# Layer norm, decayed linear attention and routed mixture-of-experts feed-forward, two sequences

A Trainium2 kernel in raw Bass, and a series of changes to it. Each change is traced through the code, then its result is given.

The kernel treats 4096 tokens as 32 chunks of 128, sixteen per sequence, and first normalises and projects them in eight groups of four chunks. High and low fp16 parts of queries and keys pass through the four slots of `parts` to the scratch tensor `qk_scr`, and three bf16 parts of the decay exponents pass through `lbS` to `lb_scr`. Attention step `n = 2 * i + b` then takes a chunk of sequence `b`: the tensor engine forms products, the scalar engine takes exponentials, and the vector engine applies them and updates the state, while expert 0 is computed alongside. Rows are scattered to `xsort`, 38 blocks pass through one of seven routed experts, and the results are gathered and added. Each engine has its own stream ordered by named semaphores, and `Region` lays later tenants over earlier ones, so a wait must separate every old reader from a new writer.

## The inputs

The reference program's inputs, by name, type and shape:

~~~text
L0_attn_x: float32 [2, 2048, 128]
L0_attn_Wq: float32 [128, 128]
L0_attn_Wk: float32 [128, 128]
L0_attn_Wv: float32 [128, 128]
L0_attn_Wo: float32 [128, 128]
L0_attn_Wf: float32 [16, 128]
L0_attn_delta: float32 [16]
L0_attn_norm_weight: float32 [128]
L0_ffn_Wr: float32 [8, 128]
L0_ffn_W1: float32 [8, 512, 128]
L0_ffn_W2: float32 [8, 128, 512]
L0_ffn_W3: float32 [8, 512, 128]
~~~

## The kernel

This version passes the check below. Parts that the changes do not touch are left out, as marked.

~~~python
from contextlib import ExitStack
import numpy as np
import concourse.bass as bass
from concourse import mybir
F32 = mybir.dt.float32
F16 = mybir.dt.float16
BF16 = mybir.dt.bfloat16
I32 = mybir.dt.int32
ALU = mybir.AluOpType
ACT = mybir.ActivationFunctionType
AX_X = mybir.AxisListType.X
P = 128
BATCH, SEQ, D = 2, 2048, 128
TOK = BATCH * SEQ
NCH = TOK // P
CPB = NCH // BATCH
H, HD = 16, 8
SUB = 64
NS = P // SUB
E, FF = 8, 512
FB = FF // P
R = E - 1
GRP = 4
NGRP = NCH // GRP
NBLK = NCH + R - 1
ROW = D + 1
LN_EPS, RMS_EPS = 1e-5, 1e-6
WS = 64.0
QS = 2.0 * WS
OS = QS * QS * WS
BIG = -1.0e30
DROWS = 3 * H + 3 * NS + SUB
NLB, NSEL = 3 * H, 3 * NS
COLS = {}
# ... lines 35 to 40 left out
NCONST = _at
NKEPT = COLS["smask"][1]
# ... lines 43 to 47 left out
    def put(name, v):
        a, b = COLS[name]
        c[:, a:b] = v
# ... lines 51 to 76 left out
    def bits(a):
        return (np.ascontiguousarray(a).view(np.uint32) >> 16).astype(np.uint16)
    return bits(left), bits(right.reshape(DROWS, H * SUB))
def build(nc, x, wqkv, wo, wrf, delta, nw, w13, w2, const, dleft, dright, out,
          qk_scr, lb_scr, xsort, ytok):
    dleft, dright = dleft.bitcast(BF16), dright.bitcast(BF16)
    with ExitStack() as ctx:
        def sb(name, shape, dt=F32):
            return ctx.enter_context(nc.sbuf_tensor(name, shape, dt))
        def sem(name):
            return ctx.enter_context(nc.semaphore(name))
        def wait(eng, s, value):
            if isinstance(value, int) and value <= 0:
                return
            eng.wait_ge(s, value)
        def at(eng, value):
            return value if isinstance(value, int) else eng.snap(value)
        def loop(eng, count, body, peel=1, start=0):
            for i in range(start, start + peel):
                body(i)
            if start + peel < count:
                with eng.Fori(start + peel, count) as i:
                    body(i)
        class Region:
            def __init__(self, name, kib):
                self.tensor, self.at, self.size = sb(name, [P, kib * 256]), 0, kib * 256
            def take(self, shape, dt=F32):
                per = 1 if dt in (F32, I32) else 2
                n = int(np.prod(shape[1:]))
                words = -(-n // per)
                a = self.at
                self.at += words
                assert self.at <= self.size, (self.at, self.size)
                v = self.tensor[0:shape[0], a:a + words]
                if dt != F32:
                    v = v.bitcast(dt)
                names = "abcd"[:len(shape) - 1]
                if len(shape) > 2:
                    v = v.rearrange(f"p ({' '.join(names)}) -> p {' '.join(names)}",
                                    **{k: m for k, m in zip(names[1:], shape[2:])})
                return v
            def again(self, at=0):
                self.at = at
        PS = ctx.enter_context(nc.psum_tensor("PS", [P, 8, 512], F32))
# ... lines 121 to 129 left out
        sdec = sb("sdec", [P, NCH, H])
        dec = sb("dec", [P, NCH * NS])
        small = sb("small", [P, 12, NCH])
        mean_var = sb("mean_var", [P, 2, GRP, 2])
# ... lines 134 to 147 left out
        Z = Region("Z", 48)
# ... lines 149 to 165 left out
        wstage = Z.take([P, 4, 2, FF])
        Z.again()
        qT = Z.take([P, TOK])
        k2 = Z.take([P, NCH, D])
        v_sb = Z.take([P, NCH, D])
        Z.again()
        w2_sb = Z.take([P, E, FB, D])
        def cc(name):
            a, b = COLS[name]
            return kept_cst[:, a:b] if b <= NKEPT else early_cst[:, a - NKEPT:b - NKEPT]
        C = Region("C", 44)
        xnT = C.take([P, 2, GRP * P])
        zero = C.take([P, NBLK, ROW])
        C.again()
        kT = C.take([P, 4, GRP * P])
        parts = C.take([P, 4, GRP, 4, P], F16)
        parts_end = C.at
        lbT = C.take([P, 8 * P])
        lbS = C.take([P, 3, 8 * P], BF16)
        lb_end = C.at
        C.again()
        ebuf = C.take([P, 2, H * SUB // 2])
        state = C.take([P, 2, NS, D])
        kd = C.take([P, 2, D])
        o1 = C.take([P, 2 * D])[:, 0:D]
        pbuf = C.take([P, 2, H * SUB])
        qk_odd = C.take([3 * HD, 2, H * P], F16)
        assert C.at == parts_end
        hid0 = C.take([P, 2, FF])
        v2 = C.take([P, 2, H * NS * HD])
        um = C.take([P, 2, NS, D])
        q_now = C.take([P, 2, P])
        o_sb = C.take([P, 2, D])
        squares = C.take([P, 2, D])
        oT = C.take([P, 2, D])
        late = C.at
        assert late >= lb_end
        qk_even = C.take([3 * HD, 2, H * P], F16)
        qk_st = (qk_even, qk_odd)
        C.again()
        silu = C.take([P, 2, FF])
        hid = C.take([P, 2, FF])
        ysb = C.take([P, 2, D])
        yt = C.take([P, NCH, D])
        C.again(late)
        xrow = C.take([P, 2, ROW])
        xsh = C.take([P, 2, P], F16)
        xsl = C.take([P, 2, P], F16)
        dL = sb("dL", [DROWS, NCH, P], BF16)
        dR = sb("dR", [DROWS, 2, H * SUB], BF16)
        class Sems(dict):
            def __missing__(self, name):
                self[name] = sem(name)
                return self[name]
        S = Sems()
        NCONSTDMA = 4
        lg = PS[:, 2:4, :].rearrange("p b (c n) -> p (b c) n", n=2 * 512 // NCH)
        rank_ps = PS[:, 4, 0:NCH * R].rearrange("p (c e) -> p c e", e=R)
        ntok_ps = PS[:, 4, NCH * R:2 * NCH * R].rearrange("p (c e) -> p e c", e=R)
        def chunk(i, b, k=0):
            return ((b - k) % 2) * CPB + i + (b - k) // 2
        LEAD = 4
        NQ = 8
        def quarter(q):
            return slice(q * NCH // NQ, (q + 1) * NCH // NQ)
        block = ctx.enter_context(nc.Block())
        @block.sync
        def _(sp):
            def load_x(i):
                for u in range(4):
                    gs = bass.ds(at(sp, (4 * i + u) * GRP), GRP)
                    wait(sp, S[f"x_in{u}"], 16 * i)
                    sp.dma_start(x_sb[:, gs, :], x.rearrange("(c p) d -> p c d", p=P)[:, gs, :]
                                 ).then_inc(S[f"x_in{u}"], 16)
            loop(sp, NGRP // 4, load_x)
            def load_w(i):
                for u in range(4):
                    e = at(sp, 4 * i + u)
                    wait(sp, S["w_lo"], 4 * i + u - 3)
                    sp.dma_start(wstage[:, u, :, :], w13[:, bass.ds(e, 1)].rearrange("p o w f -> p (o w) f")
                                 ).then_inc(S[f"stage_in{u}"], 16)
            load_w(0)
            for dst, src in ((w2_first[:], w2[:, 0]), (nw_sb[:], nw), (wo_raw, wo), (wraw, wqkv)):
                sp.dma_start(dst, src).then_inc(S["weights_in"], 16)
            for b in range(2):
                sp.dma_start(dR[0:NLB, b, :], dright[0:NLB, :]).then_inc(S["dstat_in"], 16)
                sp.dma_start(dR[NLB + NSEL:DROWS, b, :], dright[NLB + NSEL:DROWS, :]).then_inc(S["dstat_in"], 16)
            sp.dma_start(dL[NLB:DROWS, :, :], dleft.unsqueeze(1).broadcast_to([NSEL + SUB, NCH, P])
                         ).then_inc(S["dstat_in"], 16)
            load_w(1)
            def store_parts(g):
                v = g % 4
                sp.wait_ge(S["qk_hi"], 2 * g + 2)
                sp.wait_ge(S["qk_lo"], 2 * g + 2)
                if g == 4:
                    sp.wait_ge(S["qk_out0"], 16)
                    load_stack(0, 0)
                    for b in range(2):
                        load_exponents(chunk(0, b), b)
                sp.dma_start(qk_scr[g * GRP:(g + 1) * GRP].rearrange("c k r i -> r (c k) i"),
                             parts[:, v].rearrange("p c k i -> p (c k) i")).then_inc(S[f"qk_out{v}"], 16)
            def load_stack(cs, b):
                of_chunk = qk_scr[bass.ds(cs, 1)].rearrange("o k r i -> (o k) r i")
                sp.dma_start(qk_st[b][0:2 * HD], of_chunk.rearrange("(t k) (d h) i -> (k d) t (h i)", k=2, h=H)
                             ).then_inc(S[f"st_in{b}"], 16)
                sp.dma_start(qk_st[b][2 * HD:3 * HD], of_chunk[0::3].rearrange("t (d h) i -> d t (h i)", h=H)
                             ).then_inc(S[f"st_in{b}"], 16)
            def load_exponents(cs, b):
                sp.dma_start(dR[NLB:NLB + NSEL, b, :],
                             lb_scr[:, bass.ds(cs, 1)].rearrange("p o s h i -> (p o) s (h i)")
                             ).then_inc(S[f"dr_in{b}"], 16)
            def store_exponents():
                sp.wait_ge(S["lb_parts"], 3)
                for k in range(4):
                    for p in range(3):
                        sp.dma_start(lb_scr[p, 8 * k:8 * k + 8].rearrange("c s h i -> h (c s) i"),
                                     lbS[32 * k:32 * k + H, p, :].rearrange("p (n i) -> p n i", i=SUB)
                                     ).then_inc(S["lb_moved"], 16)
            def load_exponent_rows():
                sp.wait_ge(S["lb_moved"], 16 * 12)
                for p in range(3):
                    sp.dma_start(dL[p * H:(p + 1) * H].rearrange("p c (s i) -> p (c s) i", i=SUB),
                                 lb_scr[p].rearrange("c s h i -> h (c s) i")).then_inc(S["dl_in"], 16)
            for g in range(NGRP):
                store_parts(g)
                if g == 0:
                    store_exponents()
                if g == 1:
                    load_exponent_rows()
            def load_step(i):
                for b in range(2):
                    n, c = 2 * i + b, chunk(i, b)
                    tok, cs = bass.ds(at(sp, c * P), P), at(sp, c)
                    used, products_used = at(sp, n - 1), at(sp, 2 * n - 2)
                    wait(sp, S["pe_a"], products_used)
                    wait(sp, S["pe_d"], products_used)
                    if isinstance(n, int) and n == 1:
                        for v in range(4):
                            sp.wait_ge(S[f"qk_out{v}"], 16 * (NGRP // 4))
                    if not (isinstance(n, int) and n == 0):
                        load_stack(cs, b)
                    if not (isinstance(n, int) and n < 2):
                        load_exponents(cs, b)
                    if isinstance(n, int) and n == 0:
                        sp.wait_ge(S["lb_moved"], 16 * 12)
                        sp.wait_ge(S["qk_f32"], 2 * NGRP)
                    wait(sp, S["pe_i"], used)
                    sp.dma_start(q_now[:, b, :], qT[:, tok]).then_inc(S[f"q_in{b}"], 16)
            loop(sp, CPB, load_step)
            for b in range(2):
                sp.wait_ge(S[f"scattered{b}"], 16 * CPB)
            sp.wait_ge(S["pe_a"], 2 * NCH - 2)
            def load_rows(i):
                for u in range(2):
                    n = 2 * i + u
                    tok = bass.ds(at(sp, n * P), P)
                    wait(sp, S["xs_ps"], n - 1)
                    wait(sp, S["id_copied"], n - 1)
                    sp.dma_start(xrow[:, u, :], xsort[tok, :]).then_inc(S[f"xrow_in{u}"], 16)
            load_rows(0)
            for b in range(2):
                sp.wait_ge(S[f"q_in{b}"], 16 * CPB)
            sp.dma_start(w2_sb[:, 1:E], w2[:, 1:E]).then_inc(S["w2_in"], 16)
            loop(sp, NBLK // 2, load_rows, peel=0, start=1)
            for u in range(2):
                sp.wait_ge(S[f"y_out{u}"], 16 * (NBLK // 2))
            token_rows = [t[0:TOK].rearrange("(c p) d -> p c d", p=P) for t in (ytok, out)]
            for q in range(NQ):
                sp.dma_start(yt[:, quarter(q)], token_rows[0][:, quarter(q)]).then_inc(S[f"yt_in{q}"], 16)
            for q in range(NQ):
                sp.wait_ge(S["dve_out"], (q + 1) * NCH // NQ)
                sp.dma_start(token_rows[1][:, quarter(q)], yt[:, quarter(q)]).then_inc(S["stored"], 16)
            sp.wait_ge(S["stored"], 16 * NQ)
        @block.gpsimd
        def _(pool):
# ... lines 341 to 347 left out
            def low(i):
                for u in range(2):
                    g = 2 * i + u
                    cols = bass.ds(g * GRP * P, GRP * P)
                    pool.wait_ge(S["xnT_sb"], g + 1)
                    pool.wait_ge(S["xh_ready"], g + 1)
                    pool.tensor_tensor(xl[:, cols], xnT[:, u, :], xh[:, cols], ALU.subtract).then_inc(S["xl_ready"], 1)
            loop(pool, NGRP // 2, low)
            pool.dma_start(xsort.rearrange("(p n) r -> p n r", n=NBLK), zero).then_inc(S["init_out"], 16)
            pool.wait_ge(S["lbT_sb"], 1)
            pool.wait_ge(S["tot_ps"], 1)
            for p in range(2):
                pool.wait_ge(S["lb_parts"], p + 1)
                pool.tensor_tensor(lbT, lbT, lbS[:, p, :], ALU.subtract).then_inc(S["lb_rest"], 1)
            def low_parts():
                def group(i):
                    for v in range(4):
                        g = 4 * i + v
                        cols = bass.ds(g * GRP * P, GRP * P)
                        wait(pool, S[f"qk_out{v}"], 16 * i)
                        for t, src in ((0, qT[:, cols]), (1, kT[:, v, :])):
                            pool.wait_ge(S["qk_hi"], 2 * g + 1 + t)
                            pool.tensor_tensor(parts[:, v, :, 1 + t, :], src.rearrange("p (c i) -> p c i", i=P),
                                               parts[:, v, :, 3 * t, :], ALU.subtract).then_inc(S["qk_lo"], 1)
                loop(pool, NGRP // 4, group)
# ... lines 373 to 375 left out
            def scatter(n):
                b, c = n % 2, chunk(n // 2, n % 2)
                wait(pool, S[f"scattered{b}"], 16 * (n // 2))
                pool.indirect_dma_start(xsort, bass.IndirectOffsetOnAxis(ap=slot_i[:, c:c + 1], axis=0),
                                        rows[:, c, :], None).then_inc(S[f"scattered{b}"], 16)
            for n in range(NCH):
                b, c = n % 2, chunk(n // 2, n % 2)
                if n == 0:
# ... lines 384 to 386 left out
                    pool.wait_ge(S["v_ready"], NGRP)
                    pool.wait_ge(S["lb_moved"], 16 * 12)
                    pool.wait_ge(S["qk_hi"], 2 * NGRP)
                    pool.wait_ge(S["qk_lo"], 2 * NGRP)
# ... lines 391 to 396 left out
                pool.tensor_tensor(v2[:, b, :].rearrange("p (h s e) -> p h s e", s=NS, e=HD),
# ... lines 398 to 400 left out
                                   ALU.mult).then_inc(S["pool_v2"], 1)
                for k in range(n and n + LEAD, min(n + LEAD + 1, NCH)):
                    scatter(k)
            for n in range(NBLK):
# ... lines 405 to 417 left out
        def _(act):
# ... lines 419 to 422 left out
            def deviation(g):
                gs = slice(g * GRP, (g + 1) * GRP)
                act.wait_ge(S["ln_aggr"], g + 1)
                act.activation(sdv[:, gs], mean_var[:, g % 2, :, 1], ACT.Sqrt, bias=eps_ln).then_inc(S["ln_sd"], 1)
            deviation(0)
            for g in range(NGRP):
# ... lines 429 to 433 left out
                wait(act, S["xl_ready"], g - 1)
                act.activation(xnT[:, u, :], PS[:, u, :], ACT.Copy).then_inc(S["xnT_sb"], 1)
                act.activation(xh[:, g * GRP * P:(g + 1) * GRP * P], PS[:, u, :], ACT.Copy).then_inc(S["xh_ready"], 1)
                act.wait_ge(S[f"stage_in{g % 4}"], 16 * (g // 4) + 16)
                act.activation(w13h[:, g, :, 0, :], wstage[:, g % 4, :, :], ACT.Copy, scale=WS).then_inc(S["w_hi"], 1)
            act.wait_ge(S["weights_in"], 16 * 4)
            act.activation(wqh[:], wraw.rearrange("p w d -> p (w d)"), ACT.Copy, scale=WS).then_inc(S["wq_hi"], 1)
            act.wait_ge(S["forget_abs"], 1)
            act.activation(ze, ze, ACT.Exp).then_inc(S["forget_exp"], 1)
            act.wait_ge(S["router_in"], 1)
            act.activation(rexp, rl, ACT.Exp).then_inc(S["router_exp"], 1)
            act.wait_ge(S["forget_exp"], 1)
            act.activation(ze, ze, ACT.Ln, bias=one).then_inc(S["forget_ln"], 1)
            act.wait_ge(S["lbT_ps"], 1)
            act.activation(lbT, PS[:, 0:2, :].rearrange("p b n -> p (b n)"), ACT.Copy).then_inc(S["lbT_sb"], 1)
            act.wait_ge(S["lbT_sb"], 1)
            act.activation(lbS[:, 0, :], lbT, ACT.Copy).then_inc(S["lb_parts"], 1)
            act.wait_ge(S["cum_ps"], 1)
            act.activation(elb[:].rearrange("p c h -> p (c h)"), PS[:, 5, :], ACT.Exp).then_inc(S["decays"], 1)
            act.activation(sdec[:].rearrange("p c h -> p (c h)"), PS[:, 6, :], ACT.Exp).then_inc(S["decays"], 1)
            act.wait_ge(S["tot_ps"], 1)
            act.activation(dec[:].rearrange("p (k n) -> p k n", k=4), PS[:, 0:4, 0:NCH * NS // 4], ACT.Exp
                           ).then_inc(S["decays"], 1)
            def exponent_part(p):
                act.wait_ge(S["lb_rest"], p)
                act.activation(lbS[:, p, :], lbT, ACT.Copy).then_inc(S["lb_parts"], 1)
            exponent_part(1)
            def project(i):
                for v in range(4):
                    g, u = 4 * i + v, v % 2
                    if isinstance(i, int) and g == 1:
                        exponent_part(2)
                    act.wait_ge(S["q_ps"], g + 1)
                    act.activation(qT[:, bass.ds(g * GRP * P, GRP * P)], PS[:, 4 * u, :], ACT.Tanh, scale=0.5 / WS)
                    wait(act, S["qk_hi"], 2 * g - 6)
                    wait(act, S["qk_lo"], 2 * g - 6)
                    act.activation(kT[:, v, :], PS[:, 4 * u + 1, :], ACT.Tanh, scale=0.5 / WS).then_inc(S["qk_tanh"], 1)
                    act.wait_ge(S["kv_ps"], g + 1)
                    kv = PS[:, 4 * u + 2:4 * u + 4, :].rearrange("p b (c n) -> p b c n", n=2 * D)
                    of_group = bass.ds(g * GRP, GRP)
                    act.activation(k2[:, of_group, :].rearrange("p (b c) d -> p b c d", c=2), kv[:, :, :, 0:D], ACT.Tanh,
                                   scale=0.5 / WS).then_inc(S["k_tanh"], 1)
                    act.activation(v_sb[:, of_group, :].rearrange("p (b c) d -> p b c d", c=2),
                                   kv[:, :, :, D:2 * D], ACT.Copy).then_inc(S["v_ready"], 1)
            act.wait_ge(S["xl_ready"], NGRP)
            act.wait_ge(S["init_out"], 16)
# ... lines 480 to 482 left out
            act.wait_ge(S["blocks_known"], 1)
            loop(act, NGRP // 4, project)
            def attend(i):
                for b in range(2):
                    n = 2 * i + b
                    known = isinstance(n, int)
                    def has(k):
                        return not known or 0 <= n - k < NCH
                    def decays(half):
                        act.wait_ge(S["pe_d"], 2 * n + half + 1)
                        wait(act, S["dve_p"], 2 * n + half - 1)
                        act.activation(ebuf[:, half, :], PS[:, 0, :], ACT.Exp).then_inc(S["act_e"], 1)
                    if has(0):
                        decays(0)
                    if has(3):
                        u = (b - 3) % 2
                        act.wait_ge(S["pe_w"], n - 2)
                        act.wait_ge(S[f"scattered{u}"], 16 * (i + (b - 3) // 2) + 16)
                        act.activation(attn[:, bass.ds(chunk(i, b, 3), 1), :].rearrange("p o d -> p (o d)"),
                                       PS[:, 6 + u, 256:384], ACT.Copy).then_inc(S["act_attn"], 1)
                    if has(0):
                        decays(1)
                        act.wait_ge(S["g_a"], n + 1)
                        wait(act, S["g_y"], n - 1)
                        act.activation(hid0[:, b, :], PS[:, 2, :], ACT.Tanh, scale=0.5 / WS).then_inc(S["g_tanh"], 1)
                    if has(2):
                        wait(act, S["act_ss"], n - 3)
                        act.wait_ge(S["dve_o"], n - 1)
                        act.activation(squares[:, b, :], o_sb[:, b, :], ACT.Square,
                                       accum_out=ssq[:, bass.ds(chunk(i, b, 2), 1)]).then_inc(S["act_ss"], 1)
                        act.wait_ge(S["pe_t"], n - 1)
                        wait(act, S["pe_w"], n - 3)
                        act.activation(oT[:, b, :], PS[:, 4 + b, 384:512], ACT.Copy).then_inc(S["act_ot"], 1)
            act.wait_ge(S["lb_moved"], 16 * 12)
            act.wait_ge(S["qk_lo"], 2 * NGRP)
            act.wait_ge(S["k2_ready"], NGRP)
            def sorted_hi(n, u):
                act.wait_ge(S["xs_ps"], n + 1)
                wait(act, S["f_b"], n - 1)
                wait(act, S["xs_lo"], n - 1)
                act.activation(xsh[:, u, :], PS[:, u, 0:P], ACT.Copy).then_inc(S["xs_hi"], 1)
            loop(act, CPB, attend, peel=2)
            sorted_hi(0, 0)
            sorted_hi(1, 1)
            attend(CPB)
            act.wait_ge(S["pe_w"], NCH)
            act.wait_ge(S["scattered1"], 16 * CPB)
            act.activation(attn[:, NCH - 1, :], PS[:, 7, 256:384], ACT.Copy).then_inc(S["act_attn"], 1)
            def silu_of(n, u):
                act.wait_ge(S["f_a"], n + 1)
                wait(act, S["f_h"], n - 1)
                act.activation(silu[:, u, :], PS[:, 2 + 4 * u, :], ACT.Silu, scale=1.0 / WS).then_inc(S["f_silu"], 1)
            def y_copy(n, u, turn):
                act.wait_ge(S["f_y"], n + 1)
                wait(act, S[f"y_out{u}"], 16 * turn)
                act.activation(ysb[:, u, :], PS[:, 4 + u, 0:D], ACT.Copy).then_inc(S["y_sb"], 1)
            def routed(i):
                for v in range(2):
                    n, u = 2 * i + 1 + v, (1 + v) % 2
                    sorted_hi(n + 1, 1 - u)
                    silu_of(n, u)
                    y_copy(n - 1, 1 - u, i)
# ... lines 545 to 548 left out
            act.activation(sdv, ssq, ACT.Sqrt, scale=1.0 / D, bias=eps_rms).then_inc(S["rms_sd"], 1)
            loop(act, NBLK // 2 - 1, routed, start=1)
            silu_of(NBLK - 1, 1)
            y_copy(NBLK - 2, 0, NBLK // 2 - 1)
            y_copy(NBLK - 1, 1, NBLK // 2 - 1)
        @block.vector
        def _(dve):
            count = {}
            def link(ins, name):
                count[name] = count.get(name, 0) + 1
                ins.then_inc(S[name], 1)
                dve.wait_ge(S[name], count[name])
# ... lines 561 to 578 left out
            def low_w(e):
                dve.wait_ge(S["w_hi"], e + 1)
                dve.scalar_tensor_tensor(w13h[:, e, :, 1, :], wstage[:, e % 4, :, :], WS, w13h[:, e, :, 0, :],
                                         ALU.mult, ALU.subtract).then_inc(S["w_lo"], 1)
# ... lines 583 to 653 left out
            def gate(i):
                for v in range(4):
# ... lines 656 to 661 left out
                    dve.wait_ge(S["qk_f32"], 2 * g + 2)
                    wait(dve, S[f"qk_out{v}"], 16 * i)
                    for t, src in ((0, qT[:, cols]), (1, kT[:, v, :])):
                        dve.tensor_copy(parts[:, v, :, 3 * t, :], src.rearrange("p (c i) -> p c i", i=P)
# ... lines 666 to 670 left out
                    dve.scalar_tensor_tensor(keys, keys, 1.0, kv[:, :, :, 0:D], ALU.add, ALU.mult
                                             ).then_inc(S["k2_ready"], 1)
            loop(dve, NGRP // 4, gate)
            dve.wait_ge(S["lb_moved"], 16 * 12)
            dve.wait_ge(S["decays"], 3)
            dve.wait_ge(S["gates"], 2)
            dve.wait_ge(S["qk_lo"], 2 * NGRP)
            link(dve.memset(state[:, :, 0, :], 0.0), "state_zero")
            def finish(i, b):
                n = 2 * i + b
                u, c = (b - 1) % 2, chunk(i, b, 1)
                dve.wait_ge(S["pe_i"], n)
                dve.wait_ge(S["dve_s1"], n)
                dve.scalar_tensor_tensor(state[:, u, 0, :], state[:, u, 1, :], dec[:, bass.ds(c * NS + 1, 1)],
                                         um[:, u, 1, :], ALU.mult, ALU.add).then_inc(S["dve_s0"], 1)
                dve.wait_ge(S["pe_av"], n)
                wait(dve, S["dve_o"], n - 1)
                dve.tensor_tensor(o1.rearrange("p (h d) -> p h d", d=HD),
                                  PS[:, 4 + u, 256:384].rearrange("p (h d) -> p h d", d=HD),
                                  elb[:, bass.ds(c, 1), :].rearrange("p o h -> p (o h)").unsqueeze(2).broadcast_to([P, H, HD]),
                                  ALU.mult).then_inc(S["dve_o1"], 1)
                dve.wait_ge(S["dve_o1"], n)
                wait(dve, S["pe_t"], n - 2)
                wait(dve, S["act_ss"], n - 2)
                av = PS[0:SUB, 4 + u, 0:2 * D].rearrange("p (h s e) -> p h s e", s=NS, e=HD)
                for s in range(NS):
                    tok = slice(s * SUB, (s + 1) * SUB)
                    last = dve.tensor_tensor(o_sb[tok, u, :].rearrange("p (h e) -> p h e", e=HD),
                                             o1[tok, :].rearrange("p (h e) -> p h e", e=HD),
                                             av[:, :, s, :], ALU.add)
                last.then_inc(S["dve_o"], 1)
                dve.wait_ge(S["g_y"], n)
                cx = bass.ds(n - 1, 1)
                x_rows = x_sb[:, cx, :].rearrange("p o d -> p (o d)")
                dve.scalar_tensor_tensor(x_rows, PS[:, 6 + u, 384:512], g0[:, cx], x_rows,
                                         ALU.mult, ALU.add).then_inc(S["dve_y"], 1)
            def attend(i):
                for b in range(2):
                    n, c = 2 * i + b, chunk(i, b)
                    for half in range(2):
                        dve.wait_ge(S["act_e"], 2 * n + half + 1)
                        dve.wait_ge(S["pe_a"], 2 * n + half + 1)
                        wait(dve, S["pe_av"], n - 1)
                        if isinstance(n, int) and n == 0:
                            for v in range(2):
                                dve.wait_ge(S[f"qk_out{v}"], 16 * (NGRP // 4))
                        dve.tensor_tensor(pbuf[:, b, half * 512:(half + 1) * 512], ebuf[:, half, :], PS[:, 1, :],
                                          ALU.mult).then_inc(S["dve_p"], 1)
                    dve.wait_ge(S["g_tanh"], n + 1)
                    dve.scalar_tensor_tensor(hid0[:, b, :], hid0[:, b, :], 1.0, PS[:, 2, :], ALU.add, ALU.mult
                                             ).then_inc(S["g_silu"], 1)
                    dve.wait_ge(S["g_silu"], n + 1)
                    dve.wait_ge(S["g_b"], n + 1)
                    dve.tensor_tensor(hid0[:, b, :], hid0[:, b, :], PS[:, 3, :], ALU.mult).then_inc(S["g_h"], 1)
                    dve.wait_ge(S["pe_u"], n + 1)
                    wait(dve, S["dve_s0"], n - 1)
                    dve.tensor_tensor(um[:, b].rearrange("p s (h e) -> p s h e", e=HD),
                                      PS[:, 6 + b, 0:2 * D].rearrange("p (h s e) -> p s h e", s=NS, e=HD),
                                      cc("hmask").unsqueeze(1).unsqueeze(3).broadcast_to([P, NS, H, HD]),
                                      ALU.mult).then_inc(S["dve_um"], 1)
                    dve.wait_ge(S["dve_um"], n + 1)
                    wait(dve, S["pe_i"], n - 1)
                    dve.scalar_tensor_tensor(state[:, b, 1, :], state[:, b, 0, :], dec[:, bass.ds(c * NS, 1)],
                                             um[:, b, 0, :], ALU.mult, ALU.add).then_inc(S["dve_s1"], 1)
                    if not (isinstance(n, int) and n == 0):
                        finish(i, b)
            def sorted_lo(n, u, turn):
                dve.wait_ge(S[f"xrow_in{u}"], 16 * turn + 16)
                dve.tensor_copy(ids[:, bass.ds(n, 1)], xrow[:, u, D:ROW].bitcast(I32)).then_inc(S["id_copied"], 1)
                dve.wait_ge(S["xs_hi"], n + 1)
                wait(dve, S["f_b"], n - 1)
                dve.tensor_tensor(xsl[:, u, :], PS[:, u, 0:P], xsh[:, u, :], ALU.subtract).then_inc(S["xs_lo"], 1)
            loop(dve, CPB, attend, peel=2)
            sorted_lo(0, 0, 0)
            sorted_lo(1, 1, 0)
            finish(CPB, 0)
            def hidden(n, u):
                dve.wait_ge(S["f_silu"], n + 1)
                dve.wait_ge(S["f_b"], n + 1)
                wait(dve, S["f_y"], n - 1)
                dve.tensor_tensor(hid[:, u, :], silu[:, u, :], PS[:, 3 + 4 * u, :], ALU.mult).then_inc(S["f_h"], 1)
            def routed(i):
                for v in range(2):
                    n, u = 2 * i + 1 + v, (1 + v) % 2
                    sorted_lo(n + 1, 1 - u, i + 1)
                    hidden(n, u)
# ... lines 757 to 759 left out
            dve.reciprocal(rstd, sdv).then_inc(S["rms"], 1)
            loop(dve, NBLK // 2 - 1, routed, peel=0, start=1)
            hidden(NBLK - 1, 1)
            dve.wait_ge(S["x_done"], NCH)
            for q in range(NQ):
                dve.wait_ge(S[f"yt_in{q}"], 16)
                for c in range(NCH)[quarter(q)]:
# ... lines 767 to 769 left out
        def _(pe):
            def mm(out_, lhsT, rhs, start=True, stop=True):
                return pe.matmul(out_, lhsT, rhs, start=start, stop=stop)
            def split_product(out_, a_hi, a_lo, b_hi, b_lo):
                mm(out_, a_hi, b_hi, True, False)
                mm(out_, a_hi, b_lo, False, False)
                return mm(out_, a_lo, b_hi, False, True)
# ... lines 777 to 812 left out
            def project(i):
                for u in range(2):
                    g = 2 * i + u
                    cols = bass.ds(g * GRP * P, GRP * P)
                    if isinstance(g, int) and g == 1:
                        pe.wait_ge(S["slots"], 1)
                    wait(pe, S["qk_f32"], 2 * g - 2)
                    for t in range(2):
                        w = slice(t * D, (t + 1) * D)
                        last = split_product(PS[:, 4 * u + t, :], wqh[:, w], wql[:, w], xh[:, cols], xl[:, cols])
                    last.then_inc(S["q_ps"], 1)
                    wait(pe, S["k2_ready"], g - 1)
                    wait(pe, S["v_ready"], g - 1)
                    for j in range(GRP):
                        tok = bass.ds(g * GRP * P + j * P, P)
                        last = split_product(PS[:, 4 * u + 2 + j // 2, (j % 2) * 2 * D:(j % 2 + 1) * 2 * D],
                                             xh[:, tok], xl[:, tok], wqh[:, D:3 * D], wql[:, D:3 * D])
                    last.then_inc(S["kv_ps"], 1)
            loop(pe, NGRP // 2, project)
            def up(e, w, bank, hi, lo):
                for f in range(FB):
                    cols = slice(f * P, (f + 1) * P)
                    wt = [w13h[:, bass.ds(e, 1), w, part, cols].rearrange("p o f -> p (o f)") for part in range(2)]
                    last = split_product(PS[:, bank, cols], wt[0], wt[1], hi, lo)
                return last
            def down(weights, hidden, out_):
                for f in range(FB):
                    last = mm(out_, hidden[:, f * P:(f + 1) * P], weights[:, f, :], f == 0, f == FB - 1)
                return last
# ... lines 842 to 845 left out
            pe.wait_ge(S["dstat_in"], 16 * 5)
            pe.wait_ge(S["dl_in"], 16 * 3)
            pe.wait_ge(S["weights_in"], 16 * 4)
            pe.wait_ge(S["wo_ready"], 1)
            pe.wait_ge(S["state_zero"], 1)
            def step(i, b):
                n = 2 * i + b
                known = isinstance(n, int)
                def has(k):
                    return not known or 0 <= n - k < NCH
# ... lines 856 to 882 left out
                if has(0):
# ... lines 884 to 887 left out
                    wait(pe, S["dve_y"], n - 1)
                    mm(PS[:, 6 + b, 0:2 * D], kd[:, b, :], v2[:, b, :]).then_inc(S["pe_u"], 1)
                if has(1):
                    pe.wait_ge(S["dve_s1"], n)
# ... lines 892 to 895 left out
                    for s in range(NS):
                        tok = slice(s * SUB, (s + 1) * SUB)
                        last = mm(PS[tok, 4 + u, 256:384], q_now[:, u, tok], state[:, u, s, :])
                    last.then_inc(S["pe_i"], 1)
                    pe.wait_ge(S["dve_p"], 2 * n)
                    for h in range(H):
                        last = mm(PS[0:SUB, 4 + u, h * NS * HD:(h + 1) * NS * HD],
                                  pbuf[:, u, h * SUB:(h + 1) * SUB], v2[:, u, h * NS * HD:(h + 1) * NS * HD])
                    last.then_inc(S["pe_av"], 1)
                    pe.wait_ge(S["g_h"], n)
# ... lines 906 to 912 left out
            def attend(i):
                for b in range(2):
                    step(i, b)
            def turn_rows(n, u, turn):
                pe.wait_ge(S[f"xrow_in{u}"], 16 * turn + 16)
                wait(pe, S["xs_lo"], n - 1)
                pe.transpose(PS[:, u, 0:P], xrow[:, u, 0:D], cc("ident")).then_inc(S["xs_ps"], 1)
            block_expert = [pe.alloc_register(f"block_expert{k}") for k in range(5)]
            def experts_of(n, count):
                pe.load(block_expert[:count], expert[0:1, bass.ds(n, count)])
                return [pe.snap(reg, min_val=1, max_val=E - 1) for reg in block_expert[:count]]
            def up_routed(n, u, e):
                pe.wait_ge(S["xs_hi"], n + 1)
                pe.wait_ge(S["xs_lo"], n + 1)
                wait(pe, S["f_silu"], n - 1)
                wait(pe, S["f_h"], n - 1)
                for w in range(2):
                    up(e, w, 2 + 4 * u + w, xsh[:, u, :], xsl[:, u, :]).then_inc(S["f_" + "ab"[w]], 1)
            def down_routed(n, u, e):
                pe.wait_ge(S["f_h"], n + 1)
                wait(pe, S["y_sb"], n - 1)
                down(w2_sb[:, bass.ds(e, 1)].rearrange("p o f d -> p (o f) d"), hid[:, u, :], PS[:, 4 + u, 0:D]
                     ).then_inc(S["f_y"], 1)
            loop(pe, CPB, attend, peel=2)
            pe.wait_ge(S["act_e"], 2 * NCH)
            pe.wait_ge(S["dve_p"], 2 * NCH)
            turn_rows(0, 0, 0)
            turn_rows(1, 1, 0)
            step(CPB, 0)
            pe.wait_ge(S["g_h"], NCH)
            up_routed(0, 0, experts_of(0, 1)[0])
            step(CPB, 1)
            pe.wait_ge(S["act_attn"], NCH)
            pe.wait_ge(S["dve_y"], NCH)
            pe.wait_ge(S["w2_in"], 16)
            def routed(i):
                for v in range(4):
                    n, u = 4 * i + 1 + v, (1 + v) % 2
                    turn_rows(n + 1, 1 - u, 2 * i + (v + 2) // 2)
                    if v == 0:
                        e = experts_of(4 * i, 5)
                    up_routed(n, u, e[v + 1])
                    down_routed(n - 1, 1 - u, e[v])
            assert (NBLK - 2) % 4 == 0
            loop(pe, (NBLK - 2) // 4, routed)
            e = experts_of(NBLK - 2, 2)
            up_routed(NBLK - 1, 1, e[1])
            down_routed(NBLK - 2, 0, e[0])
            down_routed(NBLK - 1, 1, e[1])
def kernel(L0_attn_x, L0_attn_Wq, L0_attn_Wk, L0_attn_Wv, L0_attn_Wo, L0_attn_Wf, L0_attn_delta,
           L0_attn_norm_weight, L0_ffn_Wr, L0_ffn_W1, L0_ffn_W2, L0_ffn_W3):
    import concourse.bacc as bacc
    from concourse.bass_utils import run_bass_kernel_spmd
    dleft, dright = decay_constants()
    arrays = {
        "x": np.ascontiguousarray(L0_attn_x).reshape(TOK, D),
        "wqkv": np.ascontiguousarray(np.stack(
            [np.asarray(w).reshape(H, HD, D).transpose(1, 0, 2).reshape(D, D).T for w in (L0_attn_Wq, L0_attn_Wk)]
            + [np.asarray(L0_attn_Wv).T], 1)),
        "wo": np.ascontiguousarray(np.asarray(L0_attn_Wo).T),
# ... lines 973 to 982 left out
    args = [nc.dram_tensor(n, a.shape, mybir.dt.from_np(a.dtype), kind="ExternalInput").ap() for n, a in arrays.items()]
    args.append(nc.dram_tensor("out", (TOK, D), F32, kind="ExternalOutput").ap())
    for n, shape, dt in (("qk_scr", (NCH, 4, D, P), F16), ("lb_scr", (3, NCH, NS, H, SUB), BF16),
                         ("xsort", (NBLK * P, ROW), F32), ("ytok", (TOK + NBLK * P, D), F32)):
        args.append(nc.dram_tensor(n, shape, dt, kind="Internal").ap())
# ... lines 988 to 991 left out
~~~

## The check

Each version is built for the chip and then run in the instruction-level simulator with its race detector on. The run must end, and the outputs must be finite and agree with the reference within bounds. A version can fail by a data race (a PSUM bank conflict among them), a semaphore race, a deadlock, NaN or inf, wrong values, a read of memory that it has not written, or a refusal by the build. The simulator fills memory that was never written with NaN and refuses most reads of bytes that still belong to an earlier tile.

## Change 1, to the kernel above

~~~diff
--- before.py
+++ after.py
@@ -178,6 +178,7 @@
         zero = C.take([P, NBLK, ROW])
         C.again()
         kT = C.take([P, 4, GRP * P])
+        kT_end = C.at
         parts = C.take([P, 4, GRP, 4, P], F16)
         parts_end = C.at
         lbT = C.take([P, 8 * P])
@@ -187,16 +188,19 @@
         ebuf = C.take([P, 2, H * SUB // 2])
         state = C.take([P, 2, NS, D])
         kd = C.take([P, 2, D])
-        o1 = C.take([P, 2 * D])[:, 0:D]
-        pbuf = C.take([P, 2, H * SUB])
+        o1 = C.take([P, D])
+        assert C.at <= kT_end
+        C.again(kT_end)
         qk_odd = C.take([3 * HD, 2, H * P], F16)
-        assert C.at == parts_end
+        assert C.at == kT_end + (parts_end - kT_end) // 2
         hid0 = C.take([P, 2, FF])
-        v2 = C.take([P, 2, H * NS * HD])
         um = C.take([P, 2, NS, D])
-        q_now = C.take([P, 2, P])
         o_sb = C.take([P, 2, D])
         squares = C.take([P, 2, D])
+        assert C.at == parts_end
+        pbuf = C.take([P, 2, H * SUB])
+        v2 = C.take([P, 2, H * NS * HD])
+        q_now = C.take([P, 2, P])
         oT = C.take([P, 2, D])
         late = C.at
         assert late >= lb_end
@@ -225,7 +229,7 @@
         def chunk(i, b, k=0):
             return ((b - k) % 2) * CPB + i + (b - k) // 2
         LEAD = 4
-        NQ = 8
+        NQ = 4
         def quarter(q):
             return slice(q * NCH // NQ, (q + 1) * NCH // NQ)
         block = ctx.enter_context(nc.Block())
@@ -262,6 +266,10 @@
                     load_stack(0, 0)
                     for b in range(2):
                         load_exponents(chunk(0, b), b)
+                if g == NGRP - 1:
+                    for k in range(2):
+                        sp.wait_ge(S[f"qk_out{k}"], 16 * (NGRP // 4))
+                    load_stack(chunk(0, 1), 1)
                 sp.dma_start(qk_scr[g * GRP:(g + 1) * GRP].rearrange("c k r i -> r (c k) i"),
                              parts[:, v].rearrange("p c k i -> p (c k) i")).then_inc(S[f"qk_out{v}"], 16)
             def load_stack(cs, b):
@@ -299,12 +307,11 @@
                     used, products_used = at(sp, n - 1), at(sp, 2 * n - 2)
                     wait(sp, S["pe_a"], products_used)
                     wait(sp, S["pe_d"], products_used)
-                    if isinstance(n, int) and n == 1:
-                        for v in range(4):
+                    if isinstance(n, int) and n == 2:
+                        for v in range(2, 4):
                             sp.wait_ge(S[f"qk_out{v}"], 16 * (NGRP // 4))
-                    if not (isinstance(n, int) and n == 0):
+                    if not (isinstance(n, int) and n < 2):
                         load_stack(cs, b)
-                    if not (isinstance(n, int) and n < 2):
                         load_exponents(cs, b)
                     if isinstance(n, int) and n == 0:
                         sp.wait_ge(S["lb_moved"], 16 * 12)
@@ -504,6 +511,9 @@
                         decays(1)
                         act.wait_ge(S["g_a"], n + 1)
                         wait(act, S["g_y"], n - 1)
+                        if isinstance(n, int) and n == 0:
+                            for v in range(2, 4):
+                                act.wait_ge(S[f"qk_out{v}"], 16 * (NGRP // 4))
                         act.activation(hid0[:, b, :], PS[:, 2, :], ACT.Tanh, scale=0.5 / WS).then_inc(S["g_tanh"], 1)
                     if has(2):
                         wait(act, S["act_ss"], n - 3)
@@ -711,9 +721,6 @@
                         dve.wait_ge(S["act_e"], 2 * n + half + 1)
                         dve.wait_ge(S["pe_a"], 2 * n + half + 1)
                         wait(dve, S["pe_av"], n - 1)
-                        if isinstance(n, int) and n == 0:
-                            for v in range(2):
-                                dve.wait_ge(S[f"qk_out{v}"], 16 * (NGRP // 4))
                         dve.tensor_tensor(pbuf[:, b, half * 512:(half + 1) * 512], ebuf[:, half, :], PS[:, 1, :],
                                           ALU.mult).then_inc(S["dve_p"], 1)
                     dve.wait_ge(S["g_tanh"], n + 1)
@@ -946,11 +953,10 @@
             pe.wait_ge(S["dve_y"], NCH)
             pe.wait_ge(S["w2_in"], 16)
             def routed(i):
+                e = experts_of(4 * i, 5)
                 for v in range(4):
                     n, u = 4 * i + 1 + v, (1 + v) % 2
                     turn_rows(n + 1, 1 - u, 2 * i + (v + 2) // 2)
-                    if v == 0:
-                        e = experts_of(4 * i, 5)
                     up_routed(n, u, e[v + 1])
                     down_routed(n - 1, 1 - u, e[v])
             assert (NBLK - 2) % 4 == 0
~~~

The change rearranges the tenants of region C, issues the first `qk_odd` load inside `store_parts`, moves several `qk_out` waits, halves `NQ`, and hoists `experts_of` in `routed`. Two things are to be checked: whether every `load_stack` in `load_step` reads `qk_scr` only after the `qk_out2` and `qk_out3` stores it needs, and whether each new tenant of `parts` is written only after that slot is stored.

`loop(sp, CPB, load_step)` peels only `i = 0`, so `n` is an integer for 0 and 1 alone and the branch `n == 2` emits nothing. Slots 2 and 3 carry groups 2, 3, 6 and 7, first read as chunk 8 at step 16. At step 2 the sync engine waits for `pe_i` at 1. That increment follows `pe.wait_ge(S["dve_s1"], n)` with n = 1, and `dve_s1` stands behind `g_tanh` on the vector queue. The scalar engine issues that tanh only after `qk_out2` and `qk_out3` reach 32. Groups 0, 1, 4 and 5 follow the sync engine's own waits for 32 at g = 7. Every read follows its store.

Slots are 1024 words each from `kT_end` = 2048. `qk_odd` fills slots 0 and 1 and is loaded after those waits. `hid0` takes slot 2, behind the scalar waits; `um`, `o_sb` and `squares` take slot 3, all written after `g_tanh`. `pbuf` and `v2` now cover `lbT` and `lbS`, and their writers wait for `lb_moved` at 192. Each tenant is ordered.

Verdict: it passes the check.

Result: the version passed the check.

## Change 2, on top of change 1

~~~diff
--- before.py
+++ after.py
@@ -267,8 +267,8 @@
                     for b in range(2):
                         load_exponents(chunk(0, b), b)
                 if g == NGRP - 1:
-                    for k in range(2):
-                        sp.wait_ge(S[f"qk_out{k}"], 16 * (NGRP // 4))
+                    for v in range(2):
+                        sp.wait_ge(S[f"qk_out{v}"], 16 * (NGRP // 4))
                     load_stack(chunk(0, 1), 1)
                 sp.dma_start(qk_scr[g * GRP:(g + 1) * GRP].rearrange("c k r i -> r (c k) i"),
                              parts[:, v].rearrange("p c k i -> p (c k) i")).then_inc(S[f"qk_out{v}"], 16)
@@ -318,7 +318,7 @@
                         sp.wait_ge(S["qk_f32"], 2 * NGRP)
                     wait(sp, S["pe_i"], used)
                     sp.dma_start(q_now[:, b, :], qT[:, tok]).then_inc(S[f"q_in{b}"], 16)
-            loop(sp, CPB, load_step)
+            loop(sp, CPB, load_step, peel=2)
             for b in range(2):
                 sp.wait_ge(S[f"scattered{b}"], 16 * CPB)
             sp.wait_ge(S["pe_a"], 2 * NCH - 2)
~~~

The change renames the variable of the wait loop in `store_parts` from `k` to `v` and peels two iterations of `load_step` instead of one. Two things are to be checked: whether the last group's store reads its own slot of `parts` and increments that slot's `qk_out` semaphore, and whether the `qk_out2` and `qk_out3` waits at `n == 2` can be met.

For g = 7, `v = g % 4` sets `v` to 3. The loop `for v in range(2)` runs in the same Python function and leaves `v` at 1. `load_stack(chunk(0, 1), 1)` then issues two DMAs into `qk_odd`, words 2048 to 4096 of C. The very next DMA reads `parts[:, v]`, now slot 1, words 3072 to 4096, and increments `qk_out1`.

The Trainium skill's page on DMA bandwidth and descriptors says that sharing a queue does not order two DMAs; only a wait on the first one's completion semaphore does. The load signals `st_in1`, and the store follows it directly. So the store reads the upper half of `qk_odd` while the load writes it: a data race.

With `peel=2` the waits at `n == 2` are emitted. `qk_out2` reaches 32 from g = 2 and 6, but `qk_out3` gets 16 from g = 3 alone, so its wait for 32 can never be met. That fault comes second: the sync queue issues the racing store before `load_step`, and a deadlock shows only when all engines stand still.

Verdict: it fails with a data race.

Result: the version failed with a data race.

~~~text
RaceCondition: Single-core race (core 0)
READ(C) without proper synchronization with prior op WRITE(C) that updates st_in1 to 16, but this READ only waited on st_in1 >= 0. Both are SDMA packets (numbered per (queue, engine) ring, over the whole run, in the order their producers registered them): prior is packets on HWDGE queue of SP (qSPDynamicHW) engines 0,1,2,3,4,5,6,7,8,9,10,11,12,13,14,15 (#51 on engine 0); current is packets on HWDGE queue of SP (qSPDynamicHW) engines 0,1,2,3,4,5,6,7,8,9,10,11,12,13,14,15 (#53 on engine 0): the two DMAs spray these bytes over their engines differently (or the simulator does not know which engine [cut]
[cut]
~~~

## Change 3, on top of change 1

~~~diff
--- before.py
+++ after.py
@@ -318,7 +318,7 @@
                         sp.wait_ge(S["qk_f32"], 2 * NGRP)
                     wait(sp, S["pe_i"], used)
                     sp.dma_start(q_now[:, b, :], qT[:, tok]).then_inc(S[f"q_in{b}"], 16)
-            loop(sp, CPB, load_step)
+            loop(sp, CPB, load_step, peel=2)
             for b in range(2):
                 sp.wait_ge(S[f"scattered{b}"], 16 * CPB)
             sp.wait_ge(S["pe_a"], 2 * NCH - 2)
@@ -721,6 +721,9 @@
                         dve.wait_ge(S["act_e"], 2 * n + half + 1)
                         dve.wait_ge(S["pe_a"], 2 * n + half + 1)
                         wait(dve, S["pe_av"], n - 1)
+                        if isinstance(n, int) and n == 0:
+                            for v in range(2):
+                                dve.wait_ge(S[f"qk_out{v}"], 16 * (NGRP // 4))
                         dve.tensor_tensor(pbuf[:, b, half * 512:(half + 1) * 512], ebuf[:, half, :], PS[:, 1, :],
                                           ALU.mult).then_inc(S["dve_p"], 1)
                     dve.wait_ge(S["g_tanh"], n + 1)
~~~

The change peels two iterations of `load_step` instead of one and adds waits on `qk_out0` and `qk_out1` before the first `pbuf` write. Two things are to be checked: whether the `qk_out2` and `qk_out3` waits emitted at `n == 2` can be met where the sync queue reaches them, and whether the vector engine's added waits name counts reached without its own later work.

With `peel=2`, `n` is an integer for 0 to 3, and `n == 2` places waits for 32 on `qk_out2` and `qk_out3`. The stores of g = 2 and 6 add 16 each to the first, those of g = 3 and 7 to the second: exactly 32. All eight `store_parts` calls stand ahead of `load_step` on the sync queue, so those DMAs are issued and only have to finish. The other peeled waits keep their values, `2 * n - 2` and `n - 1`, and `Fori` covers the remaining 14 iterations. The waits can be met.

Ahead of `attend` the vector engine passes `dve.wait_ge(S["qk_lo"], 2 * NGRP)`. Pool makes those 16 increments after `qk_hi` reaches up to 16, so both counts stand at 16. Slots 0 and 1 are stored at g = 0, 4 and 1, 5, needing at most 12 of each, the first store's 16 on `qk_out0`, and the exponent moves, whose `lb_moved` at 192 the vector engine has already awaited. Nothing in that chain asks for `attend`, so 32 arrives.

Verdict: it passes the check.

Result: the version passed the check.

## Change 4, to the kernel above

~~~diff
--- before.py
+++ after.py
@@ -178,6 +178,7 @@
         zero = C.take([P, NBLK, ROW])
         C.again()
         kT = C.take([P, 4, GRP * P])
+        kT_end = C.at
         parts = C.take([P, 4, GRP, 4, P], F16)
         parts_end = C.at
         lbT = C.take([P, 8 * P])
@@ -504,6 +505,9 @@
                         decays(1)
                         act.wait_ge(S["g_a"], n + 1)
                         wait(act, S["g_y"], n - 1)
+                        if isinstance(n, int) and n == 0:
+                            for v in range(2, 4):
+                                act.wait_ge(S[f"qk_out{v}"], 16 * (NGRP // 4))
                         act.activation(hid0[:, b, :], PS[:, 2, :], ACT.Tanh, scale=0.5 / WS).then_inc(S["g_tanh"], 1)
                     if has(2):
                         wait(act, S["act_ss"], n - 3)
@@ -711,9 +715,6 @@
                         dve.wait_ge(S["act_e"], 2 * n + half + 1)
                         dve.wait_ge(S["pe_a"], 2 * n + half + 1)
                         wait(dve, S["pe_av"], n - 1)
-                        if isinstance(n, int) and n == 0:
-                            for v in range(2):
-                                dve.wait_ge(S[f"qk_out{v}"], 16 * (NGRP // 4))
                         dve.tensor_tensor(pbuf[:, b, half * 512:(half + 1) * 512], ebuf[:, half, :], PS[:, 1, :],
                                           ALU.mult).then_inc(S["dve_p"], 1)
                     dve.wait_ge(S["g_tanh"], n + 1)
~~~

The change records an offset `kT_end`, removes the vector engine's `qk_out0` and `qk_out1` waits before the first `pbuf` write, and adds `qk_out2` and `qk_out3` waits before the first `hid0` write. Two things are to be checked: whether the added scalar-engine waits can be met at that point, and whether the first `pbuf` writes are ordered after the stores that read the `parts` slots beneath them.

`qk_out2` receives 16 from g = 2 and 6, `qk_out3` from g = 3 and 7, so each ends at 32. The scalar engine passes `act.wait_ge(S["qk_lo"], 2 * NGRP)` before `attend`, so every slot is filled and those stores need no more from it. The added waits can be met. They stand behind `decays(0)` and `decays(1)` and guard `hid0`, words 6144 to 7168, which lies beyond `parts`.

`pbuf` covers words 2048 to 4096, slots 0 and 1. The first write, 512 words of `pbuf[:, 0]`, falls in slot 0, whose last store is g = 4 and is over only at `qk_out0` 32. The deleted lines waited for that count. `wait(dve, S[f"qk_out{v}"], 16 * i)` gives 16 at i = 1, and `qk_lo` says that slots are filled, not stored.

`act_e` and `pe_a` at 1 belong to step 0, whose `load_stack(0, 0)` is issued before the g = 4 store. The sync engine's wait for 32 comes only at `n == 1`. The vector engine can therefore overwrite slot 0 while that store still reads it: a data race.

Verdict: it fails with a data race.

Result: the version failed with a data race.

~~~text
RaceCondition: Single-core race (core 0)
WRITE(C) without proper synchronization with prior op READ(C) that updates qk_out0 to 32, but this WRITE only waited on qk_out0 >= 16. The prior op is SDMA packets on HWDGE queue of SP (qSPDynamicHW) engines 0,1,2,3,4,5,6,7,8,9,10,11,12,13,14,15 (#48 on engine 0).
Prior Instruction I-128 :  SP DMACopy out=[dt.float16@qk_scr_set+1048576:[[128, 128], [16384, 16], [1, 128]]] in=[dt.float16@C_set+4096:[[22528, 128], [128, 16], [1, 128]]] queue=qSPDynamicHW mode=Copy oob_is_err=True cce_op=AluOpType.bypass single_packet=False ant_dge_precooked=True  update:S[qk_out0]+=16
[cut]
~~~

## Change 5, to the kernel above

~~~diff
--- before.py
+++ after.py
@@ -451,6 +451,9 @@
             act.wait_ge(S["cum_ps"], 1)
             act.activation(elb[:].rearrange("p c h -> p (c h)"), PS[:, 5, :], ACT.Exp).then_inc(S["decays"], 1)
             act.activation(sdec[:].rearrange("p c h -> p (c h)"), PS[:, 6, :], ACT.Exp).then_inc(S["decays"], 1)
+            for p in range(1, 3):
+                act.wait_ge(S["lb_rest"], p)
+                act.activation(lbS[:, p, :], lbT, ACT.Copy).then_inc(S["lb_parts"], 1)
             act.wait_ge(S["tot_ps"], 1)
             act.activation(dec[:].rearrange("p (k n) -> p k n", k=4), PS[:, 0:4, 0:NCH * NS // 4], ACT.Exp
                            ).then_inc(S["decays"], 1)
~~~

The change adds a loop before the `tot_ps` wait that copies `lbT` into `lbS` parts 1 and 2, with the `exponent_part` calls left in place. Two things are to be checked: whether `lbS[:, 1, :]` holds the remainder after exactly one subtraction when it is stored, and whether `lb_parts` reaching 3 still means that no write to `lbS` remains.

The new loop copies `lbT` to part 1 at `lb_rest` 1, after one subtraction, then to part 2 at `lb_rest` 2. `exponent_part(1)` still follows on the scalar queue. Its wait for 1 is already met and `lbT` has been reduced twice, so it overwrites `lbS[:, 1, :]` with the third term. Part 1 is wrong when stored, a real fault that shows only in the compared values.

`lb_parts` now gets five increments: part 0, two from the loop, two from `exponent_part`. The loop supplies the third, so `sp.wait_ge(S["lb_parts"], 3)` no longer stands for the last write. `store_exponents` also follows `store_parts(0)`, which needs `qk_hi` and `qk_lo` at 2, counts of group 0. `exponent_part(2)` runs at `g == 1`, after group 0's activations, with its `lb_rest` wait already met.

The sync engine may therefore read `lbS[:, 2, :]` while the scalar engine rewrites it: a data race, met before any comparison. This rewrite repeats the same bytes, since `lbT` has not changed, so part 2 keeps its values; part 1 does not.

Verdict: it fails with a data race.

Result: the version failed with a data race.

~~~text
RaceCondition: Single-core race (core 0)
READ(C) without proper synchronization with prior op WRITE(C) which is Activation instruction #53, but this READ is only synchronized with Activation instructions through #50. The current op is SDMA packets on HWDGE queue of SP (qSPDynamicHW) engines 0,1,2,3,4,5,6,7,8,9,10,11,12,13,14,15 (#28 on engine 0).
Prior Instruction I-1038 : ACT Activation wait:S[lb_rest]>=2 out=[dt.bfloat16@C_set+16384:[[22528, 128], [1, 1024]]] in=[dt.float32@C_set+6144:[[11264, 128], [1, 1024]], 0, 1, 0] func=ActivationFunctionType.Copy  update:S[lb_parts]++1
[cut]
~~~

## Change 6, to the kernel above

~~~diff
--- before.py
+++ after.py
@@ -262,6 +262,10 @@
                     load_stack(0, 0)
                     for b in range(2):
                         load_exponents(chunk(0, b), b)
+                if g == NGRP - 1:
+                    for k in range(2):
+                        sp.wait_ge(S[f"qk_out{k}"], 16 * (NGRP // 4))
+                    load_stack(chunk(0, 1), 1)
                 sp.dma_start(qk_scr[g * GRP:(g + 1) * GRP].rearrange("c k r i -> r (c k) i"),
                              parts[:, v].rearrange("p c k i -> p (c k) i")).then_inc(S[f"qk_out{v}"], 16)
             def load_stack(cs, b):
~~~

The change issues a `load_stack` for `chunk(0, 1)` in `store_parts` at the last group, after waits on `qk_out0` and `qk_out1`, and leaves `load_step` as it was. Two things are to be checked: whether `st_in1` still counts one stack load per odd step for its waiters, and whether the `parts` slots beneath `qk_odd` have been stored before the load writes there.

Each `load_stack` adds two increments of 16 to `st_in1`, 32 per stack. `load_step` still calls it at n = 1 and at every later odd step, sixteen times, 512 in all. The new call for `chunk(0, 1)` brings the total to 544. From g = 7 on the semaphore runs one full load ahead of one per odd step, which is a fault in itself.

`qk_odd` covers words 4096 to 6144 of C: slots 2 and 3. The new waits name `qk_out0` and `qk_out1`, which guard slots 0 and 1. Slot 2's last store, g = 6, was issued just before on the same sync queue and is over only when `qk_out2` reaches 32; group 6 was filled behind `wait(dve, S[f"qk_out{v}"], 16 * i)`, a count of 16.

The Trainium skill's page on DMA bandwidth and descriptors says that sharing a queue does not order two DMAs. The load may overwrite slot 2 while the store reads it: a data race, met at this load, before step 1 loads the stack again. Slot 3 fares no better, since its own store is issued after the load.

Verdict: it fails with a data race.

Result: the version failed with a data race.

~~~text
RaceCondition: Single-core race (core 0)
WRITE(C) without proper synchronization with prior op READ(C) that updates qk_out2 to 32, but this WRITE only waited on qk_out2 >= 16. Both are SDMA packets (numbered per (queue, engine) ring, over the whole run, in the order their producers registered them): prior is packets on HWDGE queue of SP (qSPDynamicHW) engines 0,1,2,3,4,5,6,7,8,9,10,11,12,13,14,15 (#50 on engine 0); current is packets on HWDGE queue of SP (qSPDynamicHW) engines 0,1,2,3,4,5,6,7,8,9,10,11,12,13,14,15 (#51 on engine 0): the two DMAs spray these bytes over their engines differently (or the simulator does not know which en [cut]
[cut]
~~~
